# A change to a kernel

A Trainium2 kernel in Tile for eight cores. Each change is traced through the code before it is run; then its result is given, and at the end why.

## The inputs

From the reference program:

~~~python
kernel_name = 'mk_cond_seq_d1_seqx_r2_4a9d24'
~~~

The reference program's inputs, by name, type and shape, before any split over the cores:

~~~text
x: bfloat16 [2, 2048, 512]
cond_1024: bfloat16 [2, 512]
L0_cond_w_scale: bfloat16 [512, 512]
L0_cond_w_offset: bfloat16 [512, 512]
L0_cond_wq: bfloat16 [512, 512]
L0_cond_wk: bfloat16 [512, 512]
L0_cond_wv: bfloat16 [512, 512]
L0_cond_wo: bfloat16 [512, 512]
L0_cond_mlp_ln_scale: bfloat16 [512]
L0_cond_w1: bfloat16 [512, 2048]
L0_cond_w2: bfloat16 [2048, 512]
~~~

## The kernel

This version passes the check below. Parts that the changes do not touch are left out, as marked.

~~~python
import numpy as np
from concourse import mybir
import concourse.bass as bass
AF = mybir.ActivationFunctionType
OP = mybir.AluOpType
AX = mybir.AxisListType
f32 = mybir.dt.float32
bf16 = mybir.dt.bfloat16
f16 = mybir.dt.float16
L, D, NH, KD, MLP = 2048, 512, 16, 32, 2048
NT = L // 128
NCH = 4
SC = float(1.0 / np.sqrt(512.0))
SHIFT = 70.0
VS = 2.0 ** -10
EPS = 1e-5
GROUPS = [list(range(8))]
LAG = 3
LO, HI = 2.0 ** -112, 1e34
def input_shard_spec():
    return {}
def _rope_tables():
    inv = (10000.0 ** (-np.arange(0, KD, 2, dtype=np.float32) / KD)).astype(np.float32)
    ang = np.arange(L, dtype=np.float32)[:, None] * inv[None, :]
    c, s = np.cos(ang), np.sin(ang)
    cos = np.tile(np.repeat(c, 2, axis=1).T, (4, 1))
    sin = np.tile(np.stack([-s, s], axis=2).reshape(L, KD).T, (4, 1))
    tab = np.stack([cos, sin], axis=1).astype(np.float16)
    return np.ascontiguousarray(tab.reshape(128, 2, NCH, 512).transpose(2, 0, 1, 3))
def _exact_path(tc, ins, out, rope_dram, ident_dram, mask_dram):
# ... lines 31 to 37 left out
    ):
        ident = cp.tile([128, 128], f16, name="xident")
        nc.sync.dma_start(ident[:], ident_dram[:, :])
        identb = cp.tile([128, 128], bf16, name="xidentb")
        nc.vector.tensor_copy(identb[:], ident[:])
        mask = cp.tile([128, 4], f32, name="xmask")
        nc.sync.dma_start(mask[:], mask_dram[:, :])
        nhalf = cp.tile([128, 1], f32, name="xnhalf")
        nc.vector.memset(nhalf[:], -0.5)
        lnw = cp.tile([128, 4], bf16, name="xlnw")
        nc.sync.dma_start(lnw[:], ins["L0_cond_mlp_ln_scale"][:].rearrange("(k p) -> p k", p=128))
        hT = cp.tile([128, 4, L], f16, name="xhT")
        qk = [cp.tile([128, 4, L], f16, name=f"xqk{m}") for m in range(2)]
        Vx = cp.tile([128, NT, 512], bf16, name="xV")
        qm = cp.tile([128, L], f16, name="xqm")
        yall = hT[:].rearrange("p k l -> p (k l)").rearrange("p (t c) -> p t c", c=512)
        def stats(xin):
            st = wp.tile([128, 6], f32, name="xst", tag="xst")
            nc.vector.bn_stats(st[:], xin)
            mv = wp.tile([128, 2], f32, name="xmv", tag="xmv")
            nc.vector.bn_aggr(mv[:], st[:])
            ve = wp.tile([128, 1], f32, name="xve", tag="xve")
            nc.vector.tensor_scalar(ve[:], mv[:, 1:2], EPS, None, OP.add)
            rs = wp.tile([128, 1], f32, name="xrs", tag="xrs")
            nc.gpsimd.tensor_tensor(rs[:], ve[:], nhalf[:], OP.pow)
            return mv, rs
        def transposed(src, idt, dt, dst):
            tp = pp.tile([128, 4, 128], dt, name="xtp", tag="xb", bufs=2)
            for k in range(4):
                nc.tensor.transpose(tp[:, k, :], src[:, 128 * k:128 * k + 128], idt[:])
            nc.vector.tensor_copy(dst, tp[:])
        with tc.For_i(0, 2) as bb:
            xb = x[bass.ds(bb, 1), :, :].rearrange("o l d -> (o l) d")
            condT = wp.tile([128, 4], bf16, name="xcond", tag="xcond")
            nc.sync.dma_start(condT[:], cond[bass.ds(bb, 1), :].rearrange("o (k p) -> p (o k)", p=128))
            mods = []
            for nm in ("L0_cond_w_scale", "L0_cond_w_offset"):
                w = wp.tile([128, 4, 512], bf16, name="xwm", tag="xwm")
                nc.sync.dma_start(w[:], wv3(nm))
                ps = pp.tile([128, 512], f32, name="xps", tag="xa", bufs=2)
                cb_ = wp.tile([128, 4, 128], bf16, name="xcb", tag="xcb")
# ... lines 79 to 81 left out
                md = wp.tile([128, 512], f32, name="xmd", tag=f"xmd{len(mods)}", bufs=1)
                nc.vector.tensor_copy(md[:], ps[:])
                mods.append(md)
            with tc.For_i(0, NT) as t:
                xt = wp.tile([128, 512], bf16, name="xxt", tag="xxt")
                nc.sync.dma_start(xt[:], xb[bass.ds(t * 128, 128), :])
                mv, rs = stats(xt[:])
                h = wp.tile([128, 512], f32, name="xh", tag="xh")
                nc.vector.tensor_scalar(h[:], xt[:], mv[:, 0:1], rs[:], OP.subtract, OP.mult)
                nc.vector.tensor_tensor(h[:], h[:], mods[0][:], OP.mult)
                h16 = wp.tile([128, 512], f16, name="xh16", tag="xh16")
                nc.vector.tensor_tensor(h16[:], h[:], mods[1][:], OP.add)
                transposed(h16, ident, f16, hT[:, :, bass.ds(t * 128, 128)])
            for m, nm in enumerate(("L0_cond_wq", "L0_cond_wk")):
                w = wp.tile([128, 4, 512], bf16, name="xwm", tag="xwm")
                nc.sync.dma_start(w[:], wv3(nm))
                wB = wp.tile([128, 4, 512], bf16, name="xwB", tag="xwB", bufs=1)
# ... lines 99 to 101 left out
                with tc.For_i(0, NCH) as j:
                    rp = wp.tile([128, 2, 512], f16, name="xrp", tag="xrp")
                    nc.sync.dma_start(rp[:], rope_dram[bass.ds(j, 1), :, :, :].rearrange("o p a f -> (o p) a f"))
                    for cb in range(4):
                        ts = []
                        for i, ww in enumerate((w, wB)):
                            ps = pp.tile([128, 512], f32, name="xps", tag="xa", bufs=2)
                            for k in range(4):
                                nc.tensor.matmul(ps[:], ww[:, k, 128 * cb:128 * cb + 128], hT[:, k, bass.ds(j * 512, 512)], start=(k == 0), stop=(k == 3))
                            tt = wp.tile([128, 512], f32, name="xtt", tag=f"xtt{i}")
# ... lines 112 to 114 left out
            w = wp.tile([128, 4, 512], bf16, name="xwm", tag="xwm")
            nc.sync.dma_start(w[:], wv3("L0_cond_wv"))
            with tc.For_i(0, NT) as t:
                ps = pp.tile([128, 512], f32, name="xps", tag="xa", bufs=2)
# ... lines 119 to 121 left out
            with tc.For_i(0, 4) as cb:
                with tc.For_i(0, 4) as hh:
                    mk = wp.tile([128, 1], f32, name="xmk", tag="xmk")
                    nc.vector.tensor_copy(mk[:], mask[:, bass.ds(hh, 1)])
                    nc.vector.tensor_scalar(qm[:], qk[0][:, bass.ds(cb, 1), :].rearrange("p o l -> p (o l)"), mk[:], None, OP.mult)
                    with tc.For_i(0, NT) as qt:
                        S = pp.tile([128, L], f32, name="xS", tag="xS", bufs=1)
# ... lines 129 to 131 left out
                        mx = wp.tile([128, 1], f32, name="xmx", tag="xmx")
                        nc.vector.reduce_max(mx[:], S[:], axis=AX.X)
                        nm_ = wp.tile([128, 1], f32, name="xnm", tag="xnm")
                        nc.vector.tensor_scalar(nm_[:], mx[:], -SC, None, OP.mult)
                        P = wp.tile([128, L], bf16, name="xP", tag="xP")
                        sm = wp.tile([128, 1], f32, name="xsm", tag="xsm")
                        nc.scalar.activation(P[:], S[:], AF.Exp, bias=nm_[:], scale=SC, accum_out=sm[:])
                        PT = wp.tile([128, 16, 128], bf16, name="xPT", tag="xPT")
                        for q4 in range(4):
                            transposed(P[:, 512 * q4:512 * q4 + 512], identb, bf16, PT[:, 4 * q4:4 * q4 + 4, :])
                        yp = pp.tile([128, 512], f32, name="xps", tag="xa", bufs=2)
                        for kt in range(NT):
                            nc.tensor.matmul(yp[:, 0:32], PT[:, kt, :], Vx[:, kt, bass.ds(cb * 128 + hh * 32, 32)], start=(kt == 0), stop=(kt == NT - 1))
                        rc = wp.tile([128, 1], f32, name="xrc", tag="xrc")
# ... lines 146 to 148 left out
            wo = wp.tile([128, 4, 512], bf16, name="xwm", tag="xwm")
            nc.sync.dma_start(wo[:], wv3("L0_cond_wo"))
            w1 = cp.tile([128, 4, MLP], bf16, name="xw1")
            nc.sync.dma_start(w1[:], wv3("L0_cond_w1"))
            w2 = cp.tile([128, 16, 512], bf16, name="xw2")
            nc.sync.dma_start(w2[:], wv3("L0_cond_w2"))
            with tc.For_i(0, NT) as t:
                xt = wp.tile([128, 512], bf16, name="xxt", tag="xxt")
                nc.sync.dma_start(xt[:], xb[bass.ds(t * 128, 128), :])
                yT = wp.tile([128, 4, 128], f16, name="xyT", tag="xyT")
                transposed(yall[:, bass.ds(t, 1), :].rearrange("p o c -> p (o c)"), ident, f16, yT[:])
                ps = pp.tile([128, 512], f32, name="xps", tag="xa", bufs=2)
                for k in range(4):
                    nc.tensor.matmul(ps[:], yT[:, k, :], wo[:, k, :], start=(k == 0), stop=(k == 3))
                x1 = wp.tile([128, 512], f32, name="xx1", tag="xx1")
                nc.vector.tensor_tensor(x1[:], ps[:], xt[:], OP.add)
                mv, rs = stats(x1[:])
                h16 = wp.tile([128, 512], f16, name="xh16", tag="xh16")
                nc.vector.tensor_scalar(h16[:], x1[:], mv[:, 0:1], rs[:], OP.subtract, OP.mult)
                h2T = wp.tile([128, 4, 128], f16, name="xh2T", tag="xh2T")
                transposed(h16, ident, f16, h2T[:])
                nc.vector.tensor_tensor(h2T[:], h2T[:], lnw[:].unsqueeze(2).to_broadcast([128, 4, 128]), OP.mult)
                H = pp.tile([128, L], f32, name="xS", tag="xS", bufs=1)
# ... lines 172 to 174 left out
                G = wp.tile([128, 16, 128], f16, name="xG", tag="xG")
                nc.scalar.activation(G[:].rearrange("p a b -> p (a b)"), H[:], AF.Gelu_apprx_tanh)
                ps = pp.tile([128, 512], f32, name="xps", tag="xa", bufs=2)
                for m in range(16):
                    nc.tensor.matmul(ps[:], G[:, m, :], w2[:, m, :], start=(m == 0), stop=(m == 15))
                ot = wp.tile([128, 512], bf16, name="xot", tag="xot")
                nc.vector.tensor_tensor(ot[:], ps[:], x1[:], OP.add)
                nc.sync.dma_start(out[bass.ds(bb, 1), bass.ds(t * 128, 128), :].rearrange("o t d -> (o t) d"), ot[:])
def kernel(tc, ins, outs):
# ... lines 184 to 192 left out
    with tc.sbuf_pool(name="flagp", bufs=1) as fp:
        bad = fp.tile([1, 1], mybir.dt.int32, name="bad")
# ... lines 195 to 198 left out
def _fast_path(tc, ins, out, rope_dram, ident_dram, pid, b, g, bad):
# ... lines 200 to 205 left out
    ):
        ident = cp.tile([128, 128], f16, name="ident")
        condT = cp.tile([128, 4], bf16, name="condT")
        wsc = cp.tile([128, 4, 512], bf16, name="wsc")
        wof = cp.tile([128, 4, 512], bf16, name="wof")
        wraw = cp.tile([128, 4, 3, 128], bf16, name="wraw")
        wpB = cp.tile([128, 4, 2, 128], bf16, name="wpB")
        WA = cp.tile([128, 4, 2, 128], f16, name="WA")
        WB = cp.tile([128, 4, 2, 128], f16, name="WB")
        WV = cp.tile([128, 4, 128], f16, name="WV")
        xT0 = cp.tile([128, 8, 1, 4, 64], f16, name="xT0")
        xT1 = cp.tile([128, 8, 1, 4, 64], f16, name="xT1")
        xT23 = cp.tile([128, 8, 2, 4, 64], f16, name="xT23")
        xT = [xT0[:, :, 0, :, :], xT1[:, :, 0, :, :], xT23[:, :, 0, :, :], xT23[:, :, 1, :, :]]
        rope = [cp.tile([128, 2, 512], f16, name=f"rope{j}") for j in range(4)]
        qT = [cp.tile([128, 2, 512], f16, name=f"qT{j}") for j in range(4)]
        kT = [cp.tile([128, 2, 512], f16, name=f"kT{j}") for j in range(4)]
        V = [cp.tile([128, 4, 4, 33], bf16, name=f"V{j}") for j in range(4)]
        wo = cp.tile([128, 4, 512], bf16, name="wo")
        w1 = cp.tile([128, 4, MLP], bf16, name="w1")
        w2 = cp.tile([128, 16, 512], bf16, name="w2")
        lnw = cp.tile([128, 4], bf16, name="lnw")
        xres0 = cp.tile([128, 512], bf16, name="xres0")
        xres13 = cp.tile([128, 3, 512], bf16, name="xres13")
        xres = [xres0[:]] + [xres13[:, j, :] for j in range(3)]
        nhalf = cp.tile([128, 4], f32, name="nhalf")
        sane = cp.tile([128, 8], f32, name="sane")
        ones = cp.tile([128, 1], f16, name="ones")
        mpad = [cp.tile([128, 2, 4, 128], f16, name=f"mpad{j}") for j in range(2)]
        mx = cp.tile([128, NCH, 2, 4, 2], f32, name="mx")
        xo = x[:, :, :].rearrange("b (c r t) d -> b c (r t) d", c=NCH, r=8)
        wr = lambda nm: ins[nm][:, bass.ds(g * 128, 128)].rearrange("(k p) c -> p k c", p=128)
        state = {}
        def open_exchange(dst):
            cm = tc.collective(replica_groups=GROUPS, shared_outs=[dst], sems=1)
            state["cm"] = (cm, cm.__enter__(), dst)
        def run_exchange(out_ap, in_ap, between=None, **kw):
            cm, cc, dst = state.pop("cm")
            inc = cc.remote_dma_broadcast_einops(out_ap, in_ap, remote_sem=cc.sems[0], **kw)
            if between is not None:
                between()
            cc.wait_inc(cc.sems[0], inc, acquire=[dst])
            cm.__exit__(None, None, None)
        ET = mybir.EngineType
        order = tc.manual_schedule(engines={ET.PE, ET.Activation, ET.DVE, ET.Pool, ET.SP})
        order.__enter__()
        open_exchange(xT0[:])
        nc.sync.dma_start(xres0[0:64, :], xo[0, 0, bass.ds(pid * 64, 64), :])
# ... lines 254 to 258 left out
        for bb in range(2):
# ... lines 260 to 262 left out
        def loads_late():
            nc.sync.dma_start(rope[0][:], rope_dram[0])
            nc.sync.dma_start(wraw[:, :, 2, :], wr("L0_cond_wv"))
            for j in range(1, 4):
                nc.sync.dma_start(rope[j][:], rope_dram[j])
        w2v = ins["L0_cond_w2"][:, :].rearrange("(k p) c -> p k c", p=128)
        def load_wo():
            nc.sync.dma_start(lnw[:], ins["L0_cond_mlp_ln_scale"][:].rearrange("(k p) -> p k", p=128))
            nc.sync.dma_start(wo[:], ins["L0_cond_wo"][:, :].rearrange("(k p) c -> p k c", p=128))
        def load_w1(k):
            nc.sync.dma_start(w1[:, k, :], ins["L0_cond_w1"][128 * k:128 * k + 128, :])
        def load_w2(k):
            nc.sync.dma_start(w2[:, 4 * k:4 * k + 4, :], w2v[:, 4 * k:4 * k + 4, :])
# ... lines 276 to 280 left out
        warm = wp.tile([128, 128], f16, name="warm", tag="warm", bufs=1)
# ... lines 282 to 285 left out
        def swap_pairs(m):
            for h in range(2):
                nc.gpsimd.tensor_copy(wpB[:, :, m, :].rearrange("p k (i h) -> p k i h", h=2)[:, :, :, h],
                                      wraw[:, :, m, :].rearrange("p k (i h) -> p k i h", h=2)[:, :, :, 1 - h])
        def consts_late():
            for j in range(4):
                nc.gpsimd.memset(V[j][:, :, :, 32:33], VS)
            for jj in range(2):
                nc.gpsimd.memset(mpad[jj][:].bitcast(f32), 0.0)
        def ln_stats(xin):
            st = wp.tile([128, 6], f32, name="st", tag="st", bufs=4)
            nc.vector.bn_stats(st[:], xin)
            mv = wp.tile([128, 2], f32, name="mv", tag="mv", bufs=4)
            nc.vector.bn_aggr(mv[:], st[:])
            ve = wp.tile([128, 1], f32, name="ve", tag="ve", bufs=4)
            nc.vector.tensor_scalar(ve[:], mv[:, 1:2], EPS, None, OP.add)
            rs = wp.tile([128, 1], f32, name="rs", tag="rs", bufs=4)
            nc.gpsimd.tensor_tensor(rs[:], ve[:], nhalf[:, 0:1], OP.pow)
            return mv, rs
        def ln_apply(xin, h2, mv, rs):
            nc.vector.tensor_scalar(h2, xin, mv[:, 0:1], rs[:], OP.subtract, OP.mult)
        def share_norm(c, mvrs):
            xh = wp.tile([128, 512], f16, name="xh", tag="xh", bufs=4)
            ln_apply(xres[c], xh[:], *mvrs)
            return xh
        def send_tile(n):
            return wp.tile([128, 2, 4, n, 4, 64], f16, name="send", tag=f"send{n}", bufs=3 - n)
        def share_fill(send, i, xh, bb, cpy):
            tp = pp.tile([128, 4, 64], f16, name="tp", tag="S", bufs=3)
            for k in range(4):
                nc.tensor.transpose(tp[:, k, :], xh[64 * bb:64 * bb + 64, 128 * k:128 * k + 128], ident[64 * bb:64 * bb + 64, 64 * bb:64 * bb + 64])
            cpy(send[:, bb, :, i, :, :], tp[:].unsqueeze(1).to_broadcast([128, 4, 4, 64]))
        def share_run(dst, send, between=None):
            run_exchange(dst[:].rearrange("p r c k t -> p r (c k t)"), send[:].rearrange("p b d c k t -> p (b d) (c k t)"),
                         between, rearrange="R p S f -> S p R f")
        def proj_mm(m, j, w, dst):
            for k in range(4):
                nc.tensor.matmul(dst, w[:, k, m, :], xT[j][:, :, k, :], start=(k == 0), stop=(k == 3))
        def rtiles():
            t1 = wp.tile([128, 512], f16, name="t1", tag="t1", bufs=3)
            t2 = wp.tile([128, 512], f16, name="t2", tag="t2", bufs=3)
            return t1, t2
        def rope_half(m, j, h, src, dst):
            nc.vector.scalar_tensor_tensor(dst[:], src, cc_[:, 2 * h + m:2 * h + m + 1], rope[j][:, h, :], OP.add, OP.mult)
        def pad_add(eng, dst, t1, t2, p):
            for jj in range(2):
                h = 2 * p + jj
                eng.tensor_tensor(dst[64 * jj:64 * jj + 32, p, :], t1[32 * h:32 * h + 32, :], t2[32 * h:32 * h + 32, :], OP.add)
        def pad_dma(eng, dst, t1, t2):
            r = wp.tile([128, 512], f16, name="rr", tag="rr", bufs=3)
            eng.tensor_tensor(r[:], t1[:], t2[:], OP.add)
            for h in range(4):
                nc.sync.dma_start(dst[64 * (h % 2):64 * (h % 2) + 32, h // 2, :], r[32 * h:32 * h + 32, :])
        def vproj_mm(j, tag="m", bufs=1):
            vp = pp.tile([128, 4, 4, 32], f32, name="vp", tag=tag, bufs=bufs)
            vproj_part(vp, j, range(4))
            return vp
        def vproj_part(vp, j, ts):
            for t in ts:
                for k in range(4):
                    for hh in range(2):
                        nc.tensor.matmul(vp[64 * hh:64 * hh + 64, t, :, :].rearrange("p a b -> p (a b)"), xT[j][:, 2 * t + hh, k, :], WV[:, k, :],
                                         start=(k == 0), stop=(k == 3))
        wps = pp.tile([128, 128], f32, name="wps", tag="m", bufs=1)
        def dummy(n):
            for i in range(n):
                nc.tensor.matmul(wps[:], warm[:], warm[:], start=True, stop=True)
        dummy(40)
        mrs = [ln_stats(xres[0])]
        swap_pairs(1)
        swap_pairs(0)
        xh = [share_norm(0, mrs[0])]
        snd = send_tile(1)
        share_fill(snd, 0, xh[0], 0, nc.scalar.copy)
        share_fill(snd, 0, xh[0], 1, nc.vector.tensor_copy)
        def mark():
            nc.gpsimd.memset(rope[0][0:1, 0, 0:1], 0.0)
        share_run(xT0, snd, mark)
        open_exchange(xT1[:])
        loads_late()
        dummy(38)
        modp = pp.tile([128, 8], f32, name="modp", tag="acc", bufs=1)
# ... lines 368 to 371 left out
        for j in range(1, 4):
            mrs.append(ln_stats(xres[j]))
        scl = cp.tile([128, 4], f32, name="scl")
        nc.vector.tensor_copy(scl[:], modp[:, 0:4])
        for k in range(4):
            nc.vector.tensor_scalar(WA[:, k, :, :], wraw[:, k, 0:2, :], scl[:, k:k + 1], None, OP.mult)
        for k in range(4):
            nc.scalar.activation(WB[:, k, :, :], wpB[:, k, :, :], AF.Copy, scale=scl[:, k:k + 1])
        dummy(14)
        modo = pp.tile([128, 8], f32, name="modo", tag="acc", bufs=1)
# ... lines 382 to 385 left out
        dummy(8)
        ofs = cp.tile([128, 4], f16, name="ofs")
        nc.vector.tensor_copy(ofs[:], modo[:, 0:4])
        for j in range(1, 4):
            xh.append(share_norm(j, mrs[j]))
        cps = pp.tile([128, 8], f32, name="cps", tag="acc", bufs=1)
        for m in range(4):
            for k in range(4):
                nc.tensor.matmul(cps[:, m:m + 1], (wraw, wpB)[m // 2][:, k, m % 2, :], ofs[:, k:k + 1], start=(k == 0), stop=(k == 3))
        cc_ = cp.tile([128, 4], f32, name="cc")
        nc.vector.tensor_copy(cc_[:], cps[:, 0:4])
        def rope_evac(m, A, B):
            a = wp.tile([128, 512], f16, name="ra", tag="ra", bufs=2)
            b_ = wp.tile([128, 512], f16, name="rb", tag="rb", bufs=2)
            nc.scalar.activation(a[:], A, AF.Identity, bias=cc_[:, m:m + 1])
            nc.scalar.activation(b_[:], B, AF.Identity, bias=cc_[:, 2 + m:3 + m])
            return a, b_
        snd = send_tile(1)
        share_fill(snd, 0, xh[1], 0, nc.scalar.copy)
        share_fill(snd, 0, xh[1], 1, nc.vector.tensor_copy)
        share_run(xT1, snd)
        open_exchange(xT23[:])
        dummy(8)
        kq = []
        Ss = []
        for m in (1, 0):
            S = pp.tile([128, 2, 512], f32, name="S", tag="S", bufs=3)
            proj_mm(m, 0, WA, S[:, 0, :])
            proj_mm(m, 0, WB, S[:, 1, :])
            Ss.append(S)
        for i, m in enumerate((1, 0)):
            S = Ss[i]
            ra, rb = rope_evac(m, S[:, 0, :], S[:, 1, :])
            t1, t2 = rtiles()
            nc.vector.tensor_tensor(t1[:], ra[:], rope[0][:, 0, :], OP.mult)
            nc.vector.tensor_tensor(t2[:], rb[:], rope[0][:, 1, :], OP.mult)
            kq.append((t1, t2))
            pad_add(nc.vector, (qT, kT)[m][0], t1, t2, 0)
# ... lines 424 to 426 left out
        def submax(c, p, t):
            qs = slice(128 * t, 128 * t + 128)
            S = pp.tile([128, 2, 512], f32, name="S", tag="S", bufs=3)
            for h in range(2):
                nc.tensor.matmul(S[:, h, :], qT[c][64 * h:64 * h + 64, p, qs], kT[0][64 * h:64 * h + 64, p, :], start=True, stop=True)
            nc.vector.reduce_max(mx[:, c, p, t, :], S[:], axis=AX.X)
        def max_col(c, p):
            nc.vector.tensor_scalar(mpad[c % 2][:, p, :, 32::64], mx[:, c, p, :, :], -1.0, -SHIFT / SC, OP.mult, OP.add)
        def max_add(c, p):
            tq = pp.tile([128, 4, 128], f16, name="tq", tag="m", bufs=1)
            for t in range(4):
                nc.tensor.transpose(tq[:, t, :], mpad[c % 2][:, p, t, :], ident[:])
            nc.vector.tensor_tensor(qT[c][:, p, :], qT[c][:, p, :], tq[:].rearrange("p a b -> p (a b)"), OP.add)
        submax(0, 0, 0)
        submax(0, 0, 1)
        snd = send_tile(2)
        share_fill(snd, 0, xh[2], 0, nc.scalar.copy)
        share_fill(snd, 0, xh[2], 1, nc.scalar.copy)
        AB1 = pp.tile([128, 2, 512], f32, name="AB1", tag="S", bufs=3)
        A1, B1 = AB1[:, 0, :], AB1[:, 1, :]
        proj_mm(1, 1, WA, A1)
        submax(0, 0, 2)
        share_fill(snd, 1, xh[3], 0, nc.scalar.copy)
        share_fill(snd, 1, xh[3], 1, nc.scalar.copy)
        share_run(xT23, snd)
        recv0 = wp.tile([128, 8, 64], f16, name="recv", tag="recv", bufs=2)
        state["recv", 0] = recv0
        open_exchange(recv0[:])
        proj_mm(1, 1, WB, B1)
        ra, rb = rope_evac(1, A1, B1)
        submax(0, 0, 3)
        k1t = rtiles()
        nc.gpsimd.tensor_tensor(k1t[0][:], ra[:], rope[1][:, 0, :], OP.mult)
        nc.gpsimd.tensor_tensor(k1t[1][:], rb[:], rope[1][:, 1, :], OP.mult)
        vp = vproj_mm(0)
        nc.scalar.activation(V[0][:, :, :, 0:32], vp[:], AF.Copy, scale=VS)
        vp1 = vproj_mm(1, "acc", 1)
        max_col(0, 0)
        max_add(0, 0)
        nc.vector.tensor_scalar(V[1][:, :, :, 0:32], vp1[:], VS, None, OP.mult)
        pad_add(nc.vector, kT[1], *k1t, 0)
        def k_mm(j):
            A = pp.tile([128, 512], f32, name="A", tag="m", bufs=1)
            B = pp.tile([128, 512], f32, name="B", tag="m", bufs=1)
            proj_mm(1, j, WA, A[:])
            proj_mm(1, j, WB, B[:])
            ra, rb = rope_evac(1, A[:], B[:])
            t1, t2 = rtiles()
            nc.gpsimd.tensor_tensor(t1[:], ra[:], rope[j][:, 0, :], OP.mult)
            nc.gpsimd.tensor_tensor(t2[:], rb[:], rope[j][:, 1, :], OP.mult)
            pad_dma(nc.gpsimd, kT[j], t1, t2)
        def v_part(j, ts):
            if 0 in ts:
                state["vp", j] = pp.tile([128, 4, 4, 32], f32, name="vp", tag="m", bufs=1)
            vproj_part(state["vp", j], j, ts)
            if 3 in ts:
                nc.vector.tensor_scalar(V[j][:, :, :, 0:32], state["vp", j][:], VS, None, OP.mult)
        def q_half(c, h, m=0):
            if h == 0:
                state["qA", c] = pp.tile([128, 512], f32, name="A", tag="m", bufs=1)
            A = state["qA", c]
# ... lines 488 to 491 left out
            qa = wp.tile([128, 512], f16, name="qa", tag="qa", bufs=2)
            qb = wp.tile([128, 512], f16, name="qb", tag="qb", bufs=2)
# ... lines 494 to 496 left out
            state["qk"[m], c] = (qa, qb)
        def q_rope(c):
            qa, qb = state["q", c]
            t1, t2 = rtiles()
            nc.vector.tensor_tensor(t1[:], qa[:], rope[c][:, 0, :], OP.mult)
            nc.vector.tensor_tensor(t2[:], qb[:], rope[c][:, 1, :], OP.mult)
            pad_dma(nc.vector, qT[c], t1, t2)
        def k_rope(j):
            qa, qb = state["k", j]
            t1, t2 = rtiles()
            nc.vector.tensor_tensor(t1[:], qa[:], rope[j][:, 0, :], OP.mult)
            nc.vector.tensor_tensor(t2[:], qb[:], rope[j][:, 1, :], OP.mult)
            pad_add(nc.vector, kT[j], t1, t2, 0)
            pad_add(nc.gpsimd, kT[j], t1, t2, 1)
        steps = [(c, p, kt) for c in range(NCH) for p in range(2) for kt in range(NT)]
        hooks = [[] for _ in range(len(steps) + 1)]
        def at(i, fn, *a):
            hooks[i].append((fn, a))
        def pv(i):
            c, p, kt = steps[i]
            P = state.pop(("P", i))
            if kt == 0:
                state["acc"] = pp.tile([128, 4, 2, 33], f32, name="acc", tag="acc", bufs=1)
            acc = state["acc"]
            for qt in range(4):
                for h in range(2):
                    nc.tensor.matmul(acc[:, qt, h, :], P[:, h, 128 * qt:128 * qt + 128], V[kt // 4][:, kt % 4, 2 * p + h, :],
                                     start=(kt == 0 and qt == 0 and h == 0), stop=(kt == NT - 1), skip_group_check=True)
            if kt == NT - 1:
                finish_pair(c, p, acc)
        def finish_pair(c, p, acc):
            if p == 0:
                state["yb"] = wp.tile([128, 4, 128], f16, name="yb", tag="yb", bufs=2)
            yb = state["yb"]
            a0 = wp.tile([128, 8, 33], f32, name="a0", tag="a0", bufs=2)
            nc.vector.tensor_copy(a0[:], acc[:].rearrange("p a b c -> p (a b) c"))
            rc = wp.tile([128, 8], f32, name="rc", tag="rc", bufs=2)
# ... lines 534 to 539 left out
        def exchange(c):
            yb = state["yb"]
            ty = pp.tile([128, 4, 128], f16, name="ty", tag="m", bufs=1)
            for qt in range(4):
                nc.tensor.transpose(ty[:, qt, :], yb[:, qt, :], ident[:])
            if c < NCH - 1:
                ys = wp.tile([128, 8, 64], f16, name="ys", tag="ys", bufs=2)
            else:
                ys = wp.tile([128, 8, 72], f16, name="ysl", tag="ysl", bufs=1)
# ... lines 549 to 551 left out
            if c < NCH - 1:
                state["every", c] = wp.tile([128, 8, 512], bf16, name="every", tag="every", bufs=2)
                open_exchange(state["every", c][:])
            else:
                state["every", c] = wp.tile([128, 2, 8, 256], bf16, name="every", tag="every", bufs=2)
                open_exchange(state["every", c][:, 0, :, :])
        def m_wo(c, gs=range(4)):
            recv = state["recv", c]
            if 0 in gs:
                state["xp", c] = pp.tile([128, 512], f32, name="xp", tag="m", bufs=1)
# ... lines 562 to 567 left out
            x1 = wp.tile([128, 512], f32, name="x1", tag="x1", bufs=2)
# ... lines 569 to 571 left out
        def m_ln(c):
            h2 = wp.tile([128, 512], f16, name="h2", tag="h2", bufs=2)
            ln_apply(state["x1", c][:], h2[:], *state["ln", c])
            state["h2", c] = h2
        def m_tr(c):
            h2 = state["h2", c]
            th = pp.tile([128, 4, 128], f16, name="th", tag="m", bufs=1)
            for k in range(4):
                nc.tensor.transpose(th[:, k, :], h2[:, 128 * k:128 * k + 128], ident[:])
            hT = wp.tile([128, 4, 128], f16, name="hT", tag="hT", bufs=2)
            nc.vector.tensor_tensor(hT[:], th[:], lnw[:].unsqueeze(2).to_broadcast([128, 4, 128]), OP.mult)
            state["hT", c] = hT
            state["G", c] = wp.tile([128, 16, 128], f16, name="G", tag="G", bufs=2)
        def m_w1(c, m4, ms, last=False):
            hT = state["hT", c]
            if 0 in ms:
                state["hp", c, m4] = pp.tile([128, 512], f32, name="hp", tag="m", bufs=1)
# ... lines 589 to 599 left out
            hb = wp.tile([128, 512], f16, name="hb", tag="hb", bufs=3)
            nc.vector.tensor_copy(hb[:], hp[:])
            sq = wp.tile([128, 512], f16, name="sq", tag="sq", bufs=3)
# ... lines 603 to 606 left out
        def m_gelu(c, m4):
            hb, sq = state["hb", c, m4]
            nc.scalar.activation(sq[:], sq[:], AF.Tanh, scale=float(np.sqrt(2.0 / np.pi)))
            nc.vector.scalar_tensor_tensor(state["G", c][:, 4 * m4:4 * m4 + 4, :].rearrange("p a b -> p (a b)"), sq[:], 1.0, hb[:], OP.add, OP.mult)
        def m_w2(c, m8):
            if m8 == 0:
                state["op", c] = pp.tile([128, 512], f32, name="op", tag="m", bufs=1)
            op = state["op", c]
            for m in range(2 * m8, 2 * m8 + 2):
                nc.tensor.matmul(op[:], state["G", c][:, m, :], w2[:, m, :], start=(m == 0), stop=(m == 15))
        def m_out(c):
            ot = wp.tile([128, 512], bf16, name="ot", tag="ot", bufs=2)
            nc.vector.scalar_tensor_tensor(ot[:], state["op", c][:], 0.5, state["x1", c][:], OP.mult, OP.add)
            every = state["every", c]
            run_exchange(every[:], ot[:], repeat="R p f -> S p R f")
            if c + 1 < NCH - 1:
                state["recv", c + 1] = wp.tile([128, 8, 64], f16, name="recv", tag="recv", bufs=2)
            else:
                state["recv", c + 1] = wp.tile([128, 8, 72], f16, name="recvl", tag="recvl", bufs=1)
            open_exchange(state["recv", c + 1][:])
        def m_store(c):
            every = state["every", c]
            for bb in range(2):
                nc.sync.dma_start(out[bb, 512 * c:512 * c + 512, :].rearrange("(r t) d -> t r d", r=8), every[64 * bb:64 * bb + 64, :, :])
        def check_rows(recv):
            low = wp.tile([128, 1], f32, name="low", tag="low", bufs=1)
            nc.vector.tensor_reduce(low[:], recv[:, :, 64:72], AX.XY, OP.min)
            off = wp.tile([128, 1], f16, name="off", tag="off", bufs=1)
            nc.vector.tensor_scalar(off[:], low[:], -1.0, 1.0, OP.mult, OP.add)
            fps = pp.tile([1, 8], f32, name="fps", tag="S", bufs=3)
            nc.tensor.matmul(fps[:, 0:1], off[:], ones[:], start=True, stop=True)
            nc.vector.tensor_copy(bad[:], fps[:, 0:1])
        def m_last(c):
            for half in range(2):
                cs = slice(256 * half, 256 * half + 256)
                op = pp.tile([128, 256], f32, name="oph", tag="m", bufs=1)
                for m in range(16):
                    nc.tensor.matmul(op[:], state["G", c][:, m, :], w2[:, m, cs], start=(m == 0), stop=(m == 15))
                ot = wp.tile([128, 256], bf16, name="oth", tag="oth", bufs=2)
# ... lines 646 to 652 left out
        def k_part(j, h, ks):
            if 0 in ks:
                state["kA", j] = pp.tile([128, 2, 512], f32, name="S", tag="S", bufs=3) if h == 0 else state["kA", j]
            A = state["kA", j][:, h, :]
            for k in ks:
                nc.tensor.matmul(A, (WA, WB)[h][:, k, 1, :], xT[j][:, :, k, :], start=(k == 0), stop=(k == 3))
# ... lines 659 to 667 left out
        def vbias():
            cvp = pp.tile([128, 8], f32, name="cvp", tag="m", bufs=1)
            for k in range(4):
                nc.tensor.matmul(cvp[:, 0:1], wraw[:, k, 2, :], ofs[:, k:k + 1], start=(k == 0), stop=(k == 3))
            nc.vector.tensor_copy(cv[:], cvp[:, 0:1])
        def pad1():
            pad_add(nc.vector, kT[0], *kq[0], 1)
            pad_add(nc.vector, qT[0], *kq[1], 1)
            pad_add(nc.gpsimd, kT[1], *k1t, 1)
        cv = cp.tile([128, 1], f32, name="cv")
# ... lines 678 to 680 left out
        A01, A23 = (0, 1), (2, 3)
# ... lines 682 to 684 left out
        at(2, k_part, 2, 1, A01)
        at(3, k_part, 2, 1, A23)
        at(4, q_half, 3, 0, 1)
        at(5, q_half, 3, 1, 1)
        at(7, v_part, 2, A01)
        at(8, v_part, 2, A23)
        at(9, k_rope, 3)
        at(11, v_part, 3, A01)
        at(12, v_part, 3, A23)
        at(17, vbias)
# ... lines 695 to 698 left out
        subs = [((0, 1), (6, 9, 10, 13), 13, 14), ((1, 0), (23, 24, 25, 26), 26, 28), ((1, 1), (28, 29, 30, 31), 31, 38)]
# ... lines 700 to 708 left out
        at(15, q_half, 1, 0)
        at(16, q_half, 1, 1)
        at(19, q_rope, 1)
# ... lines 712 to 735 left out
        for i, (c, p, kt) in enumerate(steps):
            S = pp.tile([128, 2, 512], f32, name="S", tag="S", bufs=3)
# ... lines 738 to 740 left out
            P = wp.tile([128, 2, 512], bf16, name="P", tag="P", bufs=5)
# ... lines 742 to 752 left out
        wtail = pp.tile([128, 512], f32, name="wtail", tag="S", bufs=3)
        def warm_pe(n):
            for i in range(n):
                nc.tensor.matmul(wtail[:], warm[:], w2[:, 0, :], start=True, stop=True)
# ... lines 757 to 772 left out
~~~

## The check

Each version is built for the chip and then run in the instruction-level simulator with its race detector on. The run must end, and the outputs must be finite and agree with the reference within bounds. A version can fail by a data race, a semaphore race, a deadlock, NaN or inf, wrong values, a read of memory that it has not written, or a refusal by the build. The simulator fills memory that was never written with NaN and refuses most reads of bytes that still belong to an earlier tile. Tile gives a tile its slot at its first write; tiles of one tag take their slots in the order in which the code first writes them, while other ready work may be reordered; a deadlock over slots is found when the kernel is built. The race detector takes semaphore waits and drains, with what follows from them, as order. Queue order serves between TensorE's matmuls and transposes, except in the row-tile case below; on another engine it does not order a compute instruction's write after an earlier compute instruction's read, whatever the distance. It also counts as data races, when nothing orders them, two engines on one PSUM bank and 32-partition quadrant, reads included; two matmuls from different row tiles of one tiling mode into one bank and quadrant; and two Pool instructions in which different Q7 cores both read or both write the same 16 partitions, the cores being counted from each operand's start partition. A wait on an engine's compute instruction covers its earlier compute instructions. Most reads of SBUF or PSUM bytes last written under another tensor's name are refused, padding included.

## Change 1, to the kernel above

~~~diff
--- before.py
+++ after.py
@@ -211,12 +211,12 @@
         wraw = cp.tile([128, 4, 3, 128], bf16, name="wraw")
         wpB = cp.tile([128, 4, 2, 128], bf16, name="wpB")
         WA = cp.tile([128, 4, 2, 128], f16, name="WA")
-        WB = cp.tile([128, 4, 2, 128], f16, name="WB")
+        WB = cp.tile([128, 4, 1, 128], f16, name="WB")
+        WP = [cp.tile([128, 4, 2, 128], f16, name=f"WP{h}") for h in range(2)]
         WV = cp.tile([128, 4, 128], f16, name="WV")
         xT0 = cp.tile([128, 8, 1, 4, 64], f16, name="xT0")
-        xT1 = cp.tile([128, 8, 1, 4, 64], f16, name="xT1")
-        xT23 = cp.tile([128, 8, 2, 4, 64], f16, name="xT23")
-        xT = [xT0[:, :, 0, :, :], xT1[:, :, 0, :, :], xT23[:, :, 0, :, :], xT23[:, :, 1, :, :]]
+        xT13 = cp.tile([128, 8, 3, 4, 64], f16, name="xT13")
+        xT = [xT0[:, :, 0, :, :]] + [xT13[:, :, j, :, :] for j in range(3)]
         rope = [cp.tile([128, 2, 512], f16, name=f"rope{j}") for j in range(4)]
         qT = [cp.tile([128, 2, 512], f16, name=f"qT{j}") for j in range(4)]
         kT = [cp.tile([128, 2, 512], f16, name=f"kT{j}") for j in range(4)]
@@ -249,7 +249,8 @@
         ET = mybir.EngineType
         order = tc.manual_schedule(engines={ET.PE, ET.Activation, ET.DVE, ET.Pool, ET.SP})
         order.__enter__()
-        open_exchange(xT0[:])
+        xcm = tc.collective(replica_groups=GROUPS, shared_outs=[xT0[:], xT13[:]], sems=2)
+        xcc = xcm.__enter__()
         nc.sync.dma_start(xres0[0:64, :], xo[0, 0, bass.ds(pid * 64, 64), :])
         nc.scalar.dma_start(xres0[64:128, :], xo[1, 0, bass.ds(pid * 64, 64), :])
         nc.sync.dma_start(wraw[:, :, 1, :], wr("L0_cond_wk"))
@@ -309,15 +310,17 @@
             ln_apply(xres[c], xh[:], *mvrs)
             return xh
         def send_tile(n):
-            return wp.tile([128, 2, 4, n, 4, 64], f16, name="send", tag=f"send{n}", bufs=3 - n)
-        def share_fill(send, i, xh, bb, cpy):
-            tp = pp.tile([128, 4, 64], f16, name="tp", tag="S", bufs=3)
-            for k in range(4):
-                nc.tensor.transpose(tp[:, k, :], xh[64 * bb:64 * bb + 64, 128 * k:128 * k + 128], ident[64 * bb:64 * bb + 64, 64 * bb:64 * bb + 64])
-            cpy(send[:, bb, :, i, :, :], tp[:].unsqueeze(1).to_broadcast([128, 4, 4, 64]))
-        def share_run(dst, send, between=None):
-            run_exchange(dst[:].rearrange("p r c k t -> p r (c k t)"), send[:].rearrange("p b d c k t -> p (b d) (c k t)"),
-                         between, rearrange="R p S f -> S p R f")
+            return wp.tile([128, 2, 4, n, 4, 64], f16, name="send", tag=f"send{n}", bufs=1)
+        tps = pp.tile([128, 8, 4, 64], f16, name="tps", tag="S", bufs=3)
+        def share_tr(c, xh):
+            for bb in range(2):
+                for k in range(4):
+                    nc.tensor.transpose(tps[:, 2 * c + bb, k, :], xh[64 * bb:64 * bb + 64, 128 * k:128 * k + 128], ident[64 * bb:64 * bb + 64, 64 * bb:64 * bb + 64])
+        def share_cp(send, i, c, bb, cpy):
+            cpy(send[:, bb, :, i, :, :], tps[:, 2 * c + bb, :, :].unsqueeze(1).to_broadcast([128, 4, 4, 64]))
+        def share_trigger(i, dst, send):
+            return xcc.remote_dma_broadcast_einops(dst[:].rearrange("p r c k t -> p r (c k t)"), send[:].rearrange("p b d c k t -> p (b d) (c k t)"),
+                                                   remote_sem=xcc.sems[i], rearrange="R p S f -> S p R f")
         def proj_mm(m, j, w, dst):
             for k in range(4):
                 nc.tensor.matmul(dst, w[:, k, m, :], xT[j][:, :, k, :], start=(k == 0), stop=(k == 3))
@@ -332,7 +335,7 @@
                 h = 2 * p + jj
                 eng.tensor_tensor(dst[64 * jj:64 * jj + 32, p, :], t1[32 * h:32 * h + 32, :], t2[32 * h:32 * h + 32, :], OP.add)
         def pad_dma(eng, dst, t1, t2):
-            r = wp.tile([128, 512], f16, name="rr", tag="rr", bufs=3)
+            r = wp.tile([128, 512], f16, name="rr", tag="rr", bufs=2)
             eng.tensor_tensor(r[:], t1[:], t2[:], OP.add)
             for h in range(4):
                 nc.sync.dma_start(dst[64 * (h % 2):64 * (h % 2) + 32, h // 2, :], r[32 * h:32 * h + 32, :])
@@ -351,79 +354,95 @@
             for i in range(n):
                 nc.tensor.matmul(wps[:], warm[:], warm[:], start=True, stop=True)
         dummy(40)
+        act_cp, dve_cp = nc.scalar.copy, nc.vector.tensor_copy
         mrs = [ln_stats(xres[0])]
         swap_pairs(1)
         swap_pairs(0)
         xh = [share_norm(0, mrs[0])]
-        snd = send_tile(1)
-        share_fill(snd, 0, xh[0], 0, nc.scalar.copy)
-        share_fill(snd, 0, xh[0], 1, nc.vector.tensor_copy)
-        def mark():
-            nc.gpsimd.memset(rope[0][0:1, 0, 0:1], 0.0)
-        share_run(xT0, snd, mark)
-        open_exchange(xT1[:])
+        snd0, snd13 = send_tile(1), send_tile(3)
+        share_tr(0, xh[0])
+        share_cp(snd0, 0, 0, 0, act_cp)
+        share_cp(snd0, 0, 0, 1, dve_cp)
+        inc0 = share_trigger(0, xT0, snd0)
+        nc.gpsimd.memset(rope[0][0:1, 0, 0:1], 0.0)
         loads_late()
-        dummy(38)
+        mrs += [ln_stats(xres[1]), ln_stats(xres[2])]
+        dummy(34)
+        xh.append(share_norm(1, mrs[1]))
         modp = pp.tile([128, 8], f32, name="modp", tag="acc", bufs=1)
         for dc in range(4):
             for kc in range(4):
                 nc.tensor.matmul(modp[:, dc:dc + 1], wsc[:, kc, dc * 128:dc * 128 + 128],
                                  condT[:, kc:kc + 1], start=(kc == 0), stop=(kc == 3))
-        for j in range(1, 4):
-            mrs.append(ln_stats(xres[j]))
+        share_tr(1, xh[1])
+        mrs.append(ln_stats(xres[3]))
+        xh.append(share_norm(2, mrs[2]))
         scl = cp.tile([128, 4], f32, name="scl")
         nc.vector.tensor_copy(scl[:], modp[:, 0:4])
-        for k in range(4):
-            nc.vector.tensor_scalar(WA[:, k, :, :], wraw[:, k, 0:2, :], scl[:, k:k + 1], None, OP.mult)
-        for k in range(4):
-            nc.scalar.activation(WB[:, k, :, :], wpB[:, k, :, :], AF.Copy, scale=scl[:, k:k + 1])
-        dummy(14)
+        for h in range(2):
+            for k in range(4):
+                nc.vector.tensor_scalar(WP[h][:, k, :, :].rearrange("q p (m c) -> q m p c", m=2),
+                                        (wraw[:, k, 0:2, :], wpB[:, k, :, :])[h].rearrange("q m (p c) -> q m p c", p=2), scl[:, k:k + 1], None, OP.mult)
+        share_cp(snd13, 0, 1, 0, act_cp)
+        share_cp(snd13, 0, 1, 1, act_cp)
+        dummy(4)
         modo = pp.tile([128, 8], f32, name="modo", tag="acc", bufs=1)
         for dc in range(4):
             for kc in range(4):
                 nc.tensor.matmul(modo[:, dc:dc + 1], wof[:, kc, dc * 128:dc * 128 + 128],
                                  condT[:, kc:kc + 1], start=(kc == 0), stop=(kc == 3))
-        dummy(8)
         ofs = cp.tile([128, 4], f16, name="ofs")
         nc.vector.tensor_copy(ofs[:], modo[:, 0:4])
-        for j in range(1, 4):
-            xh.append(share_norm(j, mrs[j]))
+        xh.append(share_norm(3, mrs[3]))
+        share_tr(2, xh[2])
+        share_tr(3, xh[3])
+        share_cp(snd13, 1, 2, 0, act_cp)
+        share_cp(snd13, 1, 2, 1, act_cp)
         cps = pp.tile([128, 8], f32, name="cps", tag="acc", bufs=1)
         for m in range(4):
             for k in range(4):
                 nc.tensor.matmul(cps[:, m:m + 1], (wraw, wpB)[m // 2][:, k, m % 2, :], ofs[:, k:k + 1], start=(k == 0), stop=(k == 3))
-        cc_ = cp.tile([128, 4], f32, name="cc")
-        nc.vector.tensor_copy(cc_[:], cps[:, 0:4])
+        cc_ = cp.tile([128, 8], f32, name="cc")
+        share_cp(snd13, 2, 3, 0, dve_cp)
+        share_cp(snd13, 2, 3, 1, act_cp)
+        nc.vector.tensor_copy(cc_[:, 0:4], cps[:, 0:4])
+        for p in range(2):
+            for m in range(2):
+                nc.vector.tensor_copy(cc_[64 * m:64 * m + 64, 4 + 2 * p:6 + 2 * p], cps[64 * p:64 * p + 64, m:4:2])
+        for k in range(4):
+            nc.vector.tensor_scalar(WB[:, k, 0, :], wpB[:, k, 1, :], scl[:, k:k + 1], None, OP.mult)
+            nc.vector.tensor_scalar(WA[:, k, 1, :], wraw[:, k, 1, :], scl[:, k:k + 1], None, OP.mult)
+        inc13 = share_trigger(1, xT13, snd13)
+        xcc.wait_inc(xcc.sems[0], inc0, acquire=[xT0[:]])
+        dummy(8)
         def rope_evac(m, A, B):
             a = wp.tile([128, 512], f16, name="ra", tag="ra", bufs=2)
             b_ = wp.tile([128, 512], f16, name="rb", tag="rb", bufs=2)
             nc.scalar.activation(a[:], A, AF.Identity, bias=cc_[:, m:m + 1])
             nc.scalar.activation(b_[:], B, AF.Identity, bias=cc_[:, 2 + m:3 + m])
             return a, b_
-        snd = send_tile(1)
-        share_fill(snd, 0, xh[1], 0, nc.scalar.copy)
-        share_fill(snd, 0, xh[1], 1, nc.vector.tensor_copy)
-        share_run(xT1, snd)
-        open_exchange(xT23[:])
-        dummy(8)
-        kq = []
-        Ss = []
-        for m in (1, 0):
-            S = pp.tile([128, 2, 512], f32, name="S", tag="S", bufs=3)
-            proj_mm(m, 0, WA, S[:, 0, :])
-            proj_mm(m, 0, WB, S[:, 1, :])
-            Ss.append(S)
-        for i, m in enumerate((1, 0)):
-            S = Ss[i]
-            ra, rb = rope_evac(m, S[:, 0, :], S[:, 1, :])
-            t1, t2 = rtiles()
-            nc.vector.tensor_tensor(t1[:], ra[:], rope[0][:, 0, :], OP.mult)
-            nc.vector.tensor_tensor(t2[:], rb[:], rope[0][:, 1, :], OP.mult)
-            kq.append((t1, t2))
-            pad_add(nc.vector, (qT, kT)[m][0], t1, t2, 0)
+        def pair_mm(S, p, h):
+            for k in range(4):
+                nc.tensor.matmul(S[:, h, :], WP[h][:, k, p, :], xT[0][:, :, k, :], start=(k == 0), stop=(k == 3))
+        def pair_pad(p, t1, t2):
+            for m in range(2):
+                for jj in range(2):
+                    src_ = slice(64 * m + 32 * jj, 64 * m + 32 * jj + 32)
+                    nc.vector.tensor_tensor((qT, kT)[m][0][64 * jj:64 * jj + 32, p, :], t1[src_, :], t2[src_, :], OP.add)
+        S0 = pp.tile([128, 2, 512], f32, name="S", tag="S", bufs=3)
+        pair_mm(S0, 0, 0)
+        pair_mm(S0, 0, 1)
+        ra = wp.tile([128, 512], f16, name="ra", tag="ra", bufs=2)
+        nc.scalar.activation(ra[:], S0[:, 0, :], AF.Identity, bias=cc_[:, 4:5])
+        t1, t2 = rtiles()
+        nc.vector.tensor_tensor(t1[:], ra[:], rope[0][:, 0, :], OP.mult)
+        nc.vector.scalar_tensor_tensor(t2[:], S0[:, 1, :], cc_[:, 5:6], rope[0][:, 1, :], OP.add, OP.mult)
+        pair_pad(0, t1, t2)
         consts_late()
         for k in range(4):
             nc.gpsimd.tensor_scalar(WV[:, k, :], wraw[:, k, 2, :], scl[:, k:k + 1], None, OP.mult)
+        for k in range(4):
+            nc.gpsimd.tensor_scalar(WA[:, k, 0, :], wraw[:, k, 0, :], scl[:, k:k + 1], None, OP.mult)
         def submax(c, p, t):
             qs = slice(128 * t, 128 * t + 128)
             S = pp.tile([128, 2, 512], f32, name="S", tag="S", bufs=3)
@@ -437,33 +456,37 @@
             for t in range(4):
                 nc.tensor.transpose(tq[:, t, :], mpad[c % 2][:, p, t, :], ident[:])
             nc.vector.tensor_tensor(qT[c][:, p, :], qT[c][:, p, :], tq[:].rearrange("p a b -> p (a b)"), OP.add)
+        dummy(8)
         submax(0, 0, 0)
         submax(0, 0, 1)
-        snd = send_tile(2)
-        share_fill(snd, 0, xh[2], 0, nc.scalar.copy)
-        share_fill(snd, 0, xh[2], 1, nc.scalar.copy)
-        AB1 = pp.tile([128, 2, 512], f32, name="AB1", tag="S", bufs=3)
-        A1, B1 = AB1[:, 0, :], AB1[:, 1, :]
-        proj_mm(1, 1, WA, A1)
+        S1 = pp.tile([128, 2, 512], f32, name="S", tag="S", bufs=3)
+        pair_mm(S1, 1, 0)
         submax(0, 0, 2)
-        share_fill(snd, 1, xh[3], 0, nc.scalar.copy)
-        share_fill(snd, 1, xh[3], 1, nc.scalar.copy)
-        share_run(xT23, snd)
+        pair_mm(S1, 1, 1)
+        p1a = wp.tile([128, 512], f16, name="ra", tag="ra", bufs=2)
+        p1b = wp.tile([128, 512], f16, name="rb", tag="rb", bufs=2)
+        nc.scalar.activation(p1a[:], S1[:, 0, :], AF.Identity, bias=cc_[:, 6:7])
+        nc.scalar.activation(p1b[:], S1[:, 1, :], AF.Identity, bias=cc_[:, 7:8])
+        p1t = rtiles()
+        nc.gpsimd.tensor_tensor(p1t[0][:], p1a[:], rope[0][:, 0, :], OP.mult)
+        nc.gpsimd.tensor_tensor(p1t[1][:], p1b[:], rope[0][:, 1, :], OP.mult)
+        submax(0, 0, 3)
+        xcc.wait_inc(xcc.sems[1], inc13, acquire=[xT13[:]])
+        xcm.__exit__(None, None, None)
         recv0 = wp.tile([128, 8, 64], f16, name="recv", tag="recv", bufs=2)
         state["recv", 0] = recv0
         open_exchange(recv0[:])
-        proj_mm(1, 1, WB, B1)
-        ra, rb = rope_evac(1, A1, B1)
-        submax(0, 0, 3)
-        k1t = rtiles()
-        nc.gpsimd.tensor_tensor(k1t[0][:], ra[:], rope[1][:, 0, :], OP.mult)
-        nc.gpsimd.tensor_tensor(k1t[1][:], rb[:], rope[1][:, 1, :], OP.mult)
-        vp = vproj_mm(0)
-        nc.scalar.activation(V[0][:, :, :, 0:32], vp[:], AF.Copy, scale=VS)
-        vp1 = vproj_mm(1, "acc", 1)
+        vp0 = vproj_mm(0, "acc", 1)
+        nc.scalar.activation(V[0][:, :, :, 0:32], vp0[:], AF.Copy, scale=VS)
+        AB1 = pp.tile([128, 2, 512], f32, name="AB1", tag="S", bufs=3)
+        proj_mm(1, 1, WA, AB1[:, 0, :])
+        proj_mm(0, 1, WB, AB1[:, 1, :])
+        ra, rb = rope_evac(1, AB1[:, 0, :], AB1[:, 1, :])
         max_col(0, 0)
         max_add(0, 0)
-        nc.vector.tensor_scalar(V[1][:, :, :, 0:32], vp1[:], VS, None, OP.mult)
+        k1t = rtiles()
+        nc.vector.tensor_tensor(k1t[0][:], ra[:], rope[1][:, 0, :], OP.mult)
+        nc.vector.tensor_tensor(k1t[1][:], rb[:], rope[1][:, 1, :], OP.mult)
         pad_add(nc.vector, kT[1], *k1t, 0)
         def k_mm(j):
             A = pp.tile([128, 512], f32, name="A", tag="m", bufs=1)
@@ -599,7 +622,7 @@
                 return
             hb = wp.tile([128, 512], f16, name="hb", tag="hb", bufs=3)
             nc.vector.tensor_copy(hb[:], hp[:])
-            sq = wp.tile([128, 512], f16, name="sq", tag="sq", bufs=3)
+            sq = wp.tile([128, 512], f16, name="sq", tag="sq", bufs=2)
             nc.gpsimd.tensor_tensor(sq[:], hb[:], hb[:], OP.mult)
             nc.gpsimd.tensor_scalar(sq[:], sq[:], 0.044715, 1.0, OP.mult, OP.add)
             nc.gpsimd.tensor_tensor(sq[:], sq[:], hb[:], OP.mult)
@@ -655,7 +678,7 @@
                 state["kA", j] = pp.tile([128, 2, 512], f32, name="S", tag="S", bufs=3) if h == 0 else state["kA", j]
             A = state["kA", j][:, h, :]
             for k in ks:
-                nc.tensor.matmul(A, (WA, WB)[h][:, k, 1, :], xT[j][:, :, k, :], start=(k == 0), stop=(k == 3))
+                nc.tensor.matmul(A, (WA[:, k, 1, :], WB[:, k, 0, :])[h], xT[j][:, :, k, :], start=(k == 0), stop=(k == 3))
             if 3 not in ks:
                 return
             if h == 0:
@@ -671,8 +694,7 @@
                 nc.tensor.matmul(cvp[:, 0:1], wraw[:, k, 2, :], ofs[:, k:k + 1], start=(k == 0), stop=(k == 3))
             nc.vector.tensor_copy(cv[:], cvp[:, 0:1])
         def pad1():
-            pad_add(nc.vector, kT[0], *kq[0], 1)
-            pad_add(nc.vector, qT[0], *kq[1], 1)
+            pair_pad(1, *p1t)
             pad_add(nc.gpsimd, kT[1], *k1t, 1)
         cv = cp.tile([128, 1], f32, name="cv")
         order.__exit__(None, None, None)
@@ -682,21 +704,23 @@
         at(0, k_part, 2, 0, A01)
         at(1, k_part, 2, 0, A23)
         at(1, pad1)
+        at(4, v_part, 1, A01)
+        at(5, v_part, 1, A23)
         at(2, k_part, 2, 1, A01)
         at(3, k_part, 2, 1, A23)
-        at(4, q_half, 3, 0, 1)
-        at(5, q_half, 3, 1, 1)
-        at(7, v_part, 2, A01)
-        at(8, v_part, 2, A23)
-        at(9, k_rope, 3)
-        at(11, v_part, 3, A01)
-        at(12, v_part, 3, A23)
+        at(6, q_half, 3, 0, 1)
+        at(7, q_half, 3, 1, 1)
+        at(9, v_part, 2, A01)
+        at(10, v_part, 2, A23)
+        at(11, k_rope, 3)
+        at(13, v_part, 3, A01)
+        at(14, v_part, 3, A23)
         at(17, vbias)
         at(20, load_wo)
         for k in range(4):
             at(22 + 2 * k, load_w1, k)
             at(36 + 3 * k, load_w2, k)
-        subs = [((0, 1), (6, 9, 10, 13), 13, 14), ((1, 0), (23, 24, 25, 26), 26, 28), ((1, 1), (28, 29, 30, 31), 31, 38)]
+        subs = [((0, 1), (8, 10, 11, 12), 12, 15), ((1, 0), (24, 25, 26, 27), 27, 29), ((1, 1), (28, 29, 30, 31), 31, 38)]
         for c in (2, 3):
             o = 32 * c - 32
             subs += [((c, 0), (o + 12, o + 13, o + 16, o + 19), o + 19, o + 25), ((c, 1), (o + 22, o + 35, o + 37, o + 38), o + 38, o + 43)]
@@ -706,9 +730,9 @@
                 at(o + 2, q_half, c + 1, 0)
                 at(o + 3, q_half, c + 1, 1)
                 at(o + 7, q_rope, c + 1)
-        at(15, q_half, 1, 0)
-        at(16, q_half, 1, 1)
-        at(19, q_rope, 1)
+        at(16, q_half, 1, 0)
+        at(17, q_half, 1, 1)
+        at(20, q_rope, 1)
         for (c, p), ts, tc_, ta in subs:
             for t in range(4):
                 at(ts[t], submax, c, p, t)
~~~

### Trace

1. Hunks in order.
   - Weights: `WB` shrinks to one slot; `WP[0]`, `WP[1]` are new, 2048 B each per partition. `xT1` and `xT23` become `xT13` (12288 B, same sum).
   - Exchange: one collective `xcm` with `sems=2`, outputs `xT0`, `xT13`, replaces three `open_exchange` calls.
   - Sharing: `share_fill` with its own PSUM `tp` per call becomes `share_tr`/`share_cp` over one tile `tps` [128, 8, 4, 64] f16, tag "S"; `share_trigger` sends.
   - `rr` bufs 3 to 2; later `sq` bufs 3 to 2.
   - Prologue: new order of statistics, transposes, weight scaling, `cc_` widened to 8 columns, `pair_mm`/`pair_pad` for chunk 0, V[1] moved out.
   - `k_part` indexes `WB[:, k, 0, :]`; `pad1` uses `pair_pad(1, *p1t)`; hooks move by one to two steps.

2. PSUM size. `tps` is 8·4·64·2 = 4096 B per partition, two banks. Tag "S" already holds [128, 2, 512] f32, also 4096 B, so three slots are 6 banks; "m" and "acc" take one each, total 8. No growth.

3. Layout within `tps`. `tps[:, 2 * c + bb, k, :]` starts at byte (2c + bb)·512 + k·128. For c = 0: bb = 0 gives 0 to 511, bb = 1 gives 512 to 1023, both in the first bank of the slot. For c = 1: 1024 to 2047, same bank. For c = 2 and 3: 2048 to 4095, the second bank. So both values of `bb` for one c always share a bank.

4. The tile position of each transpose. The line is `nc.tensor.transpose(tps[:, 2 * c + bb, k, :], xh[64 * bb:64 * bb + 64, 128 * k:128 * k + 128], ident[64 * bb:64 * bb + 64, 64 * bb:64 * bb + 64])`. The input has 64 partitions, starting at 0 for bb = 0 and at 64 for bb = 1; the output is 128 partitions by 64 columns. The row position comes from the operands' start partition in SBUF, so bb = 0 sits in the row tile at 0 and bb = 1 in the row tile at 64, of one 64-row mode. The outputs start at partition 0 and cover all four quadrants in both cases.

5. Question: does anything stand between the last bb = 0 transpose and the first bb = 1 transpose? Run `share_tr(0, xh[0])`: bb = 0, k = 0..3 writes bytes 0..511; bb = 1, k = 0 follows at once and writes bytes 512..639 of the same bank. Both inputs are `xh[0]` and `ident`, finished before the first transpose. No copy lies between, since `share_cp(snd0, 0, 0, 0, act_cp)` comes after `share_tr` returns. The order is `manual_schedule`, so on PE these eight are neighbours. The only order is the PE queue.

6. Is queue order enough here? The check excepts row tiles: "two matmuls from different row tiles of one tiling mode into one bank and quadrant" is a data race. The Trainium skill's PSUM page states that different row tiles may not access one bank at the same time and that software must synchronise them; measured, they raise a collision error or give silently wrong sums. Tile's tracking gives two TensorE instructions queue order only and leaves this case to the author. Disjoint columns do not help, as the conflict is by bank and quadrant.

7. Comparison with the removed lines, for what went with them. `share_fill` allocated `tp` anew per `bb` under tag "S", and two live tiles never share a bank, so each row tile wrote its own bank. `submax` likewise sends h = 0 and h = 1 (row tiles 0 and 64) to `S[:, 0, :]` and `S[:, 1, :]`, two banks of one slot. `vproj_part` mixes halves of one bank, but by output partitions 64·hh with K = 128, so those are column tiles in different quadrants. The separation that `tp` gave is lost in `tps`. The same pattern recurs for c = 1 (first bank), c = 2 and c = 3 (second bank).

8. Across calls. `share_tr(2, ...)` ends with the row tile at 64 in the second bank and `share_tr(3, ...)` begins with row tile 0 in that same bank, with only Python between them: a second unordered pair. Between `share_tr(0)` and `share_tr(1)` copies and 34 dummies intervene, and those same-bank reads force waits, so that boundary is ordered; the inner pairs of each call are not.

9. Readers of `tps` on ACT and DVE. `act_cp` and `dve_cp` read one bank in the c = 0 and c = 3 pairs. They belong to one tensor, so the bank tracking serialises the two engines. This closes.

10. Weights. `WP[h][:, k, :, :].rearrange("q p (m c) -> q m p c", m=2)` and the source `"q m (p c) -> q m p c"` are both [128, 2, 2, 64]; `WP[h][:, k, p, :]` thus holds q in columns 0..63 and k in 64..127 for pair p. `pair_pad` reads rows 64m + 32jj, which matches. Bias: `cc_[64m.., 4+2p:6+2p]` takes `cps[64p.., m:4:2]`, columns m and m + 2, the A and B biases. Consistent.

11. `WB[:, k, 0, :]` is written from `wpB[:, k, 1, :]`; `proj_mm(0, 1, WB, ...)` and the new `k_part` read index 0. `WA[:, k, 1, :]` is written by DVE, `WA[:, k, 0, :]` by Pool before later use. `q_half` is partly left out; its weight lines cannot be read, and nothing is concluded from them. The lone printed `k_mm` would use index 1 of `WB`, but no printed line calls it.

12. Semaphores. `inc0` is waited on `xcc.sems[0]` with `acquire=[xT0[:]]` before `pair_mm`; `inc13` on `sems[1]` before `proj_mm(1, 1, ...)`. `open_exchange(recv0[:])` follows `xcm.__exit__`. Each semaphore has one increment source, so a wait is not met by the other exchange.

13. Slots. "S" goes tps, S0, submax 0, submax 1 (reuses the `tps` slot after its last copy), then S1; S0's readers precede. "acc" goes modp, modo, cps, vp0, in order. "send" sums 4096 + 12288 = 16384 B, as before (2·4096 + 8192). SBUF grows by about 1 KiB after `rr` and `sq` give back 2 KiB; the total cannot be formed. `V[1]` now comes from `v_part` at hooks 4 and 5, ahead of its use at kt = 4 with the lag of 3.

14. Forecast. No printed line shows an earlier build refusal or stuck slot. The transposes of `share_tr` place row tiles 0 and 64 in one bank and all quadrants with only queue order, in the first exchange and on every schedule. The forecast is a data race reported on `tps` at the first `share_tr`.

Verdict before the run: it fails with a data race (chance of passing: 7 in 100).

### Result

The version deadlocked.

~~~text
concourse.bass_interp.DeadlockException: Deadlock detected!
Tile cvp_965 (needed by I-966, InstMatmult from kernel.py::694) is waiting for a slot of tag 'm' of pool 'psum' (bufs=1); all of that tag's slots are held by A_949.
If the tiles on a line above must be live at the same time, raise bufs= for their tag or give some of them another tag.
Core 0, ins I-967, InstMatmult from kernel.py::694 deadlocked waiting for instruction I-966, InstMatmult from kernel.py::694 to start in instruction I-967
Core 0, ins I-968, InstMatmult from kernel.py::694 deadlocked waiting for instruction I-967, InstMatmult from kernel.py::694 to start in instruction I-968
Core 0, ins I-970, InstTensorCopy from kernel.py::695 deadlocked waiting for instruction I-969, InstMatmult from kernel.py::694 to complete in instruction I-970
Core 0, ins I-971, InstMatmult from kernel.py::512 deadlocked waiting for instruction I-969, InstMatmult from kernel.py::694 to start in instruction I-971
Core 0, ins I-972, InstMatmult from kernel.py::512 deadlocked waiting for instruction I-971, InstMatmult from kernel.py::512 to start in instruction I-972
Core 0, ins I-975, InstTensorScalarPtr from kernel.py::517 deadlocked waiting for instruction I-972, InstMatmult from kernel.py::512 to complete in instruction I-975
Core 0, ins I-975, InstTensorScalarPtr from kernel.py::517 deadlocked waiting for instruction I-970, InstTensorCopy from kernel.py::695 to start in instruction I-975
Core 0, ins I-976, InstDMACopy from kernel.py::519 deadlocked waiting for instruction I-975, InstTensorScalarPtr from kernel.py::517 to complete in instruction I-976
Core 0, ins I-977, InstDMACopy from kernel.py::519 deadlocked waiting for instruction I-975, InstTensorScalarPtr fro
~~~

## Trying a fix

The message says `cvp_965`, first written by I-966 at line 694 in `vbias`, waits for the single slot of tag 'm', held by `A_949`. The change moved `at(16, q_half, 1, 1)` to hook 17. `q_half(1, 0)` at 16 allocates `A` in `state["qA", 1]`, and `A` lives until the half at 17. `at(17, vbias)` is registered earlier, so `cvp` asks for the slot between the halves. I-971 (line 512, likely the second half) waits behind cvp's I-969 on TensorE, and the likely reader of `A`, I-975, waits for it: a cycle. The message is cut after I-977. `vbias` must run outside the pair; hook 18 holds no printed user of 'm'. Steps 5 to 8's row tile conflict remains: `tps` needs one bank per `bb`.

~~~diff
--- before.py
+++ after.py
@@ -316,7 +316,7 @@
             for bb in range(2):
                 for k in range(4):
-                    nc.tensor.transpose(tps[:, 2 * c + bb, k, :], xh[64 * bb:64 * bb + 64, 128 * k:128 * k + 128], ident[64 * bb:64 * bb + 64, 64 * bb:64 * bb + 64])
+                    nc.tensor.transpose(tps[:, 4 * bb + c, k, :], xh[64 * bb:64 * bb + 64, 128 * k:128 * k + 128], ident[64 * bb:64 * bb + 64, 64 * bb:64 * bb + 64])
         def share_cp(send, i, c, bb, cpy):
-            cpy(send[:, bb, :, i, :, :], tps[:, 2 * c + bb, :, :].unsqueeze(1).to_broadcast([128, 4, 4, 64]))
+            cpy(send[:, bb, :, i, :, :], tps[:, 4 * bb + c, :, :].unsqueeze(1).to_broadcast([128, 4, 4, 64]))
         def share_trigger(i, dst, send):
             return xcc.remote_dma_broadcast_einops(dst[:].rearrange("p r c k t -> p r (c k t)"), send[:].rearrange("p b d c k t -> p (b d) (c k t)"),
@@ -716,5 +716,5 @@
         at(13, v_part, 3, A01)
         at(14, v_part, 3, A23)
-        at(17, vbias)
+        at(18, vbias)
         at(20, load_wo)
         for k in range(4):
~~~

Both halves of `q_half` finish with `A` before `cvp` asks for the slot, well before the exchange of chunk 0, the likely user of `cv`. In `tps`, `bb` 0 fills bytes 0 to 2047 and `bb` 1 the next bank, so each bank sees one row tile; sizes are unchanged. The remaining risk is a hidden fault: the Pool `pad_add` of `k1t` reads at start partition 96 with cores 0 and 1, and its order after the `p1t` multiplies is not evident. Chance of passing: 62 in 100.

The patched version passed the check.

The run confirms that the build now finds slots and that no race is reported; the patched version was not run on a chip. It cures the slot cycle at the cost of running `vbias` one hook later. Registering it after `at(17, q_half, 1, 1)` should also serve, but that was not run. The `tps` hunk, untested alone, is not proven needed; chunk 2's transposes now wait for chunk 1's copies. The readings of I-971 and I-975 and the use of `cv` guess at left-out lines.

## Why change 1 failed

`at` appends, so the hooks of one step are listed in order of registration; the loop that runs them is left out, but the message shows I-971 waiting for the last matmul of `vbias`. Tile frees a slot only after its tile's last accessor. With `bufs=1`, a user of tag "m" may therefore not stand between the two halves of `q_half`. In the kernel before the change the halves stood at 15 and 16, so `A` was finished before `vbias` at 17. The build stops there, so no program exists.

The trace in hindsight. Step 13 went wrong. Under "Slots" it walked "S" and "acc" and never "m", the tag used by the moved `q_half` and `v_part` hooks. Step 1 recorded that "hooks move by one to two steps" without asking which stayed put, and step 14's "No printed line shows an earlier build refusal or stuck slot" rested on that gap. Listing hooks 15 to 17 in order of registration would have shown the conflict; the allocation under `if h == 0:`, `cvp` and the `at` lines are all printed.

Steps 3 to 8 name a second fault, two row tiles in one bank of `tps` with only queue order between. It breaks a stated rule of the check and of the Trainium skill's PSUM page, but the failing version never reached the race detector, so no run showed it. The patched version does not have it. Even if real it could not come first: a cycle over slots stops the build before any simulation.

To carry over. When a change shifts hooks, list every hook that allocates from a one-slot tag, unmoved ones included, in order of registration within each step. Check that none of them first writes another tile of the same tag between the hook that opens a tile and the later hook that finishes it.
